# A change to a kernel

A Trainium2 kernel in raw Bass. Each change is traced through the code before it is run; then its result is given, and at the end why.

## The inputs

From the reference program:

~~~python
kernel_name = 'mk_cond_seq_d4_seqx_r8_f69d2c'
~~~

The reference program's inputs, by name, type and shape:

~~~text
x: float32 [64, 32, 128]
condB_safetyscore: float32 [64]
itok_B_6_14: int32 [64]
itok_B_0_7: int32 [64]
condB_theta: float32 [64]
condB_phi: float32 [64]
L0_cond_U: float32 [128, 32]
L0_cond_V: float32 [128, 32]
L0_cond_safety_bias: float32 [128]
L0_cond_gate_w1: float32 [32, 128]
L0_cond_gate_b1: float32 [32]
L0_cond_gate_w2: float32 [1, 32]
L0_cond_gate_b2: float32 [1]
L0_cond_resp_w: float32 [128, 32]
L0_cond_resp_b: float32 [128]
L1_cond_ln_g: float32 [128]
L1_cond_ln_b: float32 [128]
L1_cond_subj_emb: float32 [32, 64]
L1_cond_hyp_w1: float32 [64, 128]
L1_cond_hyp_b1: float32 [128]
L1_cond_hyp_w2: float32 [128, 128]
L1_cond_hyp_b2: float32 [128]
L1_cond_sty_w1: float32 [128, 64]
L1_cond_sty_b1: float32 [64]
L1_cond_sty_w2: float32 [64, 256]
L1_cond_sty_b2: float32 [256]
L1_cond_router_w: float32 [128, 8]
L1_cond_exp_w1: float32 [8, 128, 512]
L1_cond_exp_b1: float32 [8, 512]
L1_cond_exp_w2: float32 [8, 512, 128]
L1_cond_exp_b2: float32 [8, 128]
L2_cond_Wi: float32 [8, 128, 512]
L2_cond_bi: float32 [8, 512]
L2_cond_Wo: float32 [8, 512, 128]
L2_cond_bo: float32 [8, 128]
L2_cond_gamma: float32 [8, 128]
L2_cond_beta: float32 [8, 128]
~~~

## The kernel

This version passes the check below. Parts that the changes do not touch are left out, as marked.

~~~python
import concourse.bass as bass
from concourse import mybir
from contextlib import ExitStack
F32, BF16, I32 = mybir.dt.float32, mybir.dt.bfloat16, mybir.dt.int32
ALU, ACT, AX = mybir.AluOpType, mybir.ActivationFunctionType, mybir.AxisListType
P = 128
D = 128
NS, T = 64, 32
NT = NS * T
TILES = NT // P
SPT = P // T
GT = 4
GROUPS = TILES // GT
GW = GT * P
SPG = GT * SPT
R = 32
PK = 8
VO = 64
E = 8
FF = 512
FC = FF // P
# ... lines 22 to 28 stand in the diff
PI = 3.141592653589793
PI2_HI, PI2_LO = 6.28125, 2 * PI - 6.28125
ROUND = 12582912.0
def cond_seq_kernel(nc, x, score, ids1, ids2, theta, phi, U, V, safety_bias, gate_w1, gate_b1, gate_w2,
                    gate_b2, resp_w, resp_b, ln_g, ln_b, subj_emb, hyp_w1, hyp_b1, hyp_w2, hyp_b2,
                    sty_w1, sty_b1, sty_w2, sty_b2, router_w, exp_w1, exp_b1, exp_w2, exp_b2,
                    Wi, bi, Wo, bo, gamma2, beta2, out):
    ctx = ExitStack()
    with ctx:
        def sb(name, shape, dt=F32):
            return ctx.enter_context(nc.sbuf_tensor(name, shape, dt))
        def sem(name):
            return ctx.enter_context(nc.semaphore(name))
        w2 = sb("w2", [P, E, FC, D])
# ... lines 43 to 48 left out
        b2blk = sb("b2blk", [P, RING, D])
        w1 = sb("w1", [P, E, FF])
        bo8 = sb("bo8", [E, D])
        boT = sb("boT", [P, NB2])
        gb = sb("gb", [P, NB2, 2, D])
# ... lines 54 to 57 left out
        PANEL = (PK + 1) * R
# ... lines 59 to 77 left out
        id1 = sb("id1", [SUBJ, NS], I32)
# ... lines 79 to 84 left out
        mapx = sb("mapx", [P, TILES], I32)
        seN = sb("seN", [NS, SE])
        onesf = sb("onesf", [NS, T])
# ... lines 88 to 97 left out
        io128 = sb("io128", [P, P], BF16)
        iob16 = sb("iob16", [P, NB1], BF16)
        down8 = sb("down8", [P, TILES, E])
        segm = sb("segm", [P, E, TILES])
        ones8 = sb("ones8", [P, E])
        pidx = sb("pidx", [P, 1])
        pmod, pmod2 = sb("pmod", [P, 1]), sb("pmod2", [P, 1])
        tokb2 = sb("tokb2", [NS, T])
        pmodi = sb("pmodi", [P, 1], I32)
        pidxi = sb("pidxi", [P, 1], I32)
        mhalf = sb("mhalf", [P, 2])
        iob = sb("iob", [P, NB1])
        bstep = sb("bstep", [P, TILES])
        sstep = sb("sstep", [P, TILES])
        big = sb("big", [P, 4 * NT])
        tiles_of = lambda a: a.rearrange("p (i d) -> p i d", d=D)
        X = tiles_of(big[:, 0:NT])
# ... lines 115 to 122 left out
        edram = nc.dram_tensor("expert_rows", [NB1 * P, D], F32).ap()
        sid = sb("sid", [SUBJ, NS])
        idf = sb("idf", [SUBJ, NS])
        gw1T = sb("gw1T", [D, R])
        rwT = sb("rwT", [R, D])
        pooledT = sb("pooledT", [D, NS])
# ... lines 129 to 163 left out
        both = rt("both", BF16)
# ... lines 165 to 184 left out
        id2f = sb("id2f", [NS, 1])
        a2 = sb("a2", [NS, E], BF16)
        a2f = sb("a2f", [NS, E])
        cnt2 = sb("cnt2", [P, E])
        cmp2 = sb("cmp2", [P, E, TILES])
        nb2, cb2, cbe2 = (sb(n, [P, E]) for n in ("nb2", "cb2", "cbe2"))
        slot2, slot2e = sb("slot2", [NS, 1]), sb("slot2e", [NS, E])
        io88 = sb("io88", [NS, SPT, NB2])
        oh88 = sb("oh88", [NS, SPT, NB2])
        tokv = sb("tokv", [NS, T])
        sback = sb("sback", [NS, 1])
        cmpb2 = sb("cmpb2", [P, NB2, E])
        bex2f = sb("bex2f", [P, NB2])
        bex2i = sb("bex2i", [P, NB2], I32)
# ... lines 199 to 203 left out
        trigs = sb("trigs", [NS, SPT, NB2 * 8])
        trig2 = sb("trig2", [P, NB2, 8])
        pad2, cst2f = sb("pad2", [P, E]), sb("cst2f", [P, NB2])
        cpad2 = sb("cpad2", [P, NB2, E])
        cst2 = sb("cst2", [P, NB2], I32)
        io4 = sb("io4", [P, NB2])
        hg = sb("hg", [P, RING, D])
# ... lines 211 to 220 stand in the diff
        x2 = sb("x2", [P, RING, D])
        st2, mv2 = sb("st2", [P, 6]), sb("mv2", [P, RING, 2])
        ve2, rs2 = (sb(n, [P, RING]) for n in ("ve2", "rs2"))
        YF = 3 * NT + P
# ... lines 225 to 227 left out
        ps = [ctx.enter_context(nc.psum_tensor(f"bank{i}", [P, 512], F32)) for i in range(8)]
# ... lines 229 to 239 left out
                 (col[0:SH // 2, c_sb1:c_sb1 + 1], vec(sty_b1)),
                 (col[:, c_sg:c_sg + 1], vec(sty_b2[0:D])), (col[:, c_sbt:c_sbt + 1], vec(sty_b2[D:2 * D]))]
# ... lines 242 to 264 stand in the diff
         h0T_ps, hT_raw, tmean_ready, centred_even, centred_odd, sq_ready, tvar_ready, tstd_ready, h_scaled, h_ready, last_ready, key_ready, perm_ready, mapx_ps, mapx_ready, logit_ps, hrow_ps,
         hrow_sb, h_stored, logit_shift, logit_exp, onehots, rank_ps, places, eqb_ready, tok_ready, tile_ready, ohp_pool, slp_ready, map_in,
         map_ps, map_ready, a2_ready, rank2_ps, oh88_ready, map2_ps, map2_ready, ang_ready, trig_ready,
         trig8_ready, trigt_ready, trig_ps, gb_ready, cst2_ready, x2pad_ready, hgb_ready, bexp_ready, bias_ps, bias_ready, row_T_ps, row_T_sb,
         up_ps, hidA_sb, hidB_sb, down_ps, es_ready, x2_ready, xT2_ps, xT2_sb, up2_ps, hid2_sb, down2_ps,
         ve2_ready, rs2_ready, yo_ready, c_x2a, b_stats, b_aggr, n_yg, n_yb, n_rot) = map(sem, """
         ld_uv ld_ids ld_small ld_w2 ld_w1 ld_wo ld_rows consts act_own dve_own pool_own gs_zero gs_gram gram_ready
         gs_z gs_rep gs_outer piv_ready gs_root gs_norm t_ready tn_ready foldB_sb gs_mask pooled_sb xt_ps xt_sb pooled_ps sid_ready side_ps side_sb crow_ready fold_ps fold_sb style_exp z_exp
         str_in str_ps resp_ps x1_ready var_ready std_ready nmr_ready h0A_ready h0B_ready h0T_ps hT_raw tmean_ready centred_even centred_odd
         sq_ready tvar_ready tstd_ready h_scaled h_ready last_ready key_ready perm_ready mapx_ps mapx_ready logit_ps hrow_ps hrow_sb h_stored logit_shift logit_exp
         onehots rank_ps places eqb_ready tok_ready tile_ready ohp_pool slp_ready map_in map_ps map_ready a2_ready rank2_ps oh88_ready
         map2_ps map2_ready ang_ready trig_ready trig8_ready trigt_ready trig_ps gb_ready cst2_ready x2pad_ready hgb_ready bexp_ready bias_ps bias_ready
# ... lines 277 to 286 stand in the diff
        yo_stored, last_stored = sem("yo_stored"), sem("last_stored")
        block = ctx.enter_context(nc.Block())
# ... lines 289 to 297 left out
        def over_tokens(g):
            return hT[:, g * GW:(g + 1) * GW].rearrange("p (s t) -> p s t", t=T), slice(g * SPG, (g + 1) * SPG)
        def spread(t, ss):
            return t[:, ss].unsqueeze(2).to_broadcast([P, SPG, T])
        @block.sync
        def _(sp):
            sp.dma_start(QU[:, 0:R], U).then_inc(ld_uv, 16)
            sp.dma_start(QV[:, VO:VO + R], V).then_inc(ld_uv, 16)
            for dst, src in IDS:
# ... lines 307 to 317 stand in the diff
                             g128(hrow, g)).then_inc(h_stored, 16)
            def bias_rows(b, r):
                e = sp.value_load(bexi[0:1, b:b + 1], min_val=0, max_val=E - 1)
                if b >= RING:
# ... lines 322 to 335 stand in the diff
                sp.dma_start(ws[:, b % RING, :], up_weights2(e)).then_inc(wi_ready[b % RING], 16)
            def step1(b, r):
                if b >= NB1 - RING:
                    first_weights2(b)
# ... lines 340 to 358 stand in the diff
                    if q == 0:
# ... lines 360 to 372 stand in the diff
        @block.gpsimd
        def _(pool):
            count = [0]
            def const(ins):
                count[0] += 1
                ins.then_inc(consts, 1)
                pool.wait_ge(consts, count[0])
            const(pool.memset(pan[0][:, PK, :], 0.0))
            const(pool.affine_select(out=pan[0][:, PK, :], in_=pan[0][:, PK, :], compare_op=ALU.not_equal, fill=1.0, base=0,
                                     pattern=[[-1, R]], channel_multiplier=1))
            const(pool.affine_select(out=pan[0][:, PK, :], in_=pan[0][:, PK, :], compare_op=ALU.not_equal, fill=1.0, base=-VO,
                                     pattern=[[-1, R]], channel_multiplier=1))
            for dst, pattern, base, mult in FIRST_IOTAS:
                const(pool.iota(dst, pattern=pattern, base=base, channel_multiplier=mult,
                                allow_small_or_imprecise_dtypes=True))
            assert count[0] == N_FIRST
            steps = [0]
            def link(ins):
                steps[0] += 1
                ins.then_inc(pool_own, 1)
                pool.wait_ge(pool_own, steps[0])
            pool.wait_ge(ld_ids, 16 * len(IDS))
            link(pool.tensor_copy(id2f[:], id2[:]))
            link(pool.tensor_copy(less[:], id2row[:]))
# ... lines 397 to 403 stand in the diff
                                     pattern=[[-1, P]], channel_multiplier=1))
            const(pool.memset(mean4[:], 1.0 / T))
            const(pool.affine_select(out=mean4[:], in_=mean4[:], compare_op=ALU.is_ge, fill=0.0, base=0,
# ... lines 407 to 440 stand in the diff
            two = slice(0, 2)
            link(pool.tensor_scalar(angk[:, two], smp[:, 1:3], 1.0 / (2 * PI), ROUND, ALU.mult, ALU.add))
            link(pool.tensor_scalar(angk[:, two], angk[:, two], -ROUND, None, ALU.add))
            link(pool.tensor_scalar(angr[:, two], angk[:, two], PI2_HI, None, ALU.mult))
            link(pool.tensor_tensor(ang[:, two], smp[:, 1:3], angr[:, two], ALU.subtract))
            link(pool.tensor_scalar(angr[:, 2:4], angk[:, two], PI2_LO, None, ALU.mult))
            link(pool.tensor_tensor(angr[:, two], ang[:, two], angr[:, 2:4], ALU.subtract))
            link(pool.tensor_scalar(angr[:, 2:4], angr[:, two], PI / 2, None, ALU.add))
# ... lines 449 to 454 stand in the diff
                pool.tensor_tensor(h, h, spread(tmean, ss), ALU.subtract).then_inc(centred_even, 1)
            for g in range(GROUPS):
# ... lines 457 to 460 left out
            for g in range(0, GROUPS, 2):
# ... lines 462 to 472 left out
            for n in range(POOL_OH):
                pool.tensor_scalar(ohp[:, n, :], io128[:], slp[:, n // 2, n % 2:n % 2 + 1], None, ALU.is_equal).then_inc(ohp_pool, 1)
            pool.wait_ge(eqb_ready, 1)
            pool.tensor_scalar(tokb[:, :, 1, :], eqb[:], pidx[:], 0.0, ALU.mult, ALU.add).then_inc(tok_ready, 1)
            pool.wait_ge(h_stored, 16 * GROUPS)
            pool.wait_ge(map_ready, 1)
            def power(m):
# ... lines 480 to 483 left out
                pool.tensor_tensor(rs2[:, two], ve2[:, two], mhalf[:, 0:2], ALU.pow).then_inc(rs2_ready, 1)
            for b in range(NB1):
                if b >= RING:
                    pool.wait_ge(row_T_ps, b - RING + 1)
                pool.indirect_dma_start(
                    out=hg[:, b % RING, :], out_offset=None, in_=hdram,
# ... lines 490 to 497 stand in the diff
                for k in range(2):
                    pool.indirect_dma_start(
                        out=yg[:, i, k, :], out_offset=None, in_=edram,
                        in_offset=bass.IndirectOffsetOnAxis(ap=sloti[:, i, k:k + 1], axis=0)).then_inc(yg_ready[i % RING], 16)
            def rows_out(j):
                pool.wait_ge(yo_ready, j // 2 + 1)
                pool.indirect_dma_start(
                    out=out.rearrange("s t d -> (s t) d"), in_=yo[:, j, :], in_offset=None,
                    out_offset=bass.IndirectOffsetOnAxis(ap=map2[:, j:j + 1], axis=0),
                    bounds_check=NT - 1, oob_is_err=False).then_inc(last_stored, 16)
# ... lines 508 to 519 left out
        def _(act):
# ... lines 521 to 534 left out
            def gain(g):
                act.wait_ge(h0T_ps, g + 1)
                act.activation(hT[:, g * GW:(g + 1) * GW], ps[H0T_BANK[g % 2]][:], ACT.Identity,
                               bias=col[:, c_lnb:c_lnb + 1], scale=col[:, c_lng:c_lng + 1]).then_inc(hT_raw, 1)
            def columns_of_x(g):
                act.wait_ge(xt_ps, g + 1)
                act.activation(xT[:, g * GW:(g + 1) * GW], ps[RESP_BANK[g]][:], ACT.Copy).then_inc(xt_sb, 1)
            def beside(i):
                if i == 14:
                    act.wait_ge(ld_small, 16 * N_SMALL)
                    act.wait_ge(side_ps, 1)
                    act.activation(gw1T[:], ps[5][:, 0:R], ACT.Copy)
# ... lines 547 to 556 stand in the diff
                    act.activation(seT[:], ps[5][0:SE, 0:NS], ACT.Copy).then_inc(side_sb, 1)
# ... lines 558 to 582 stand in the diff
                p, k = divmod(i, PK)
                act.wait_ge(piv_ready, i + 1)
                act.activation(gsn[:, i:i + 1], pan[p][:, k, i:i + 1], ACT.Sqrt).then_inc(gs_root, 1)
                act.wait_ge(gs_root, i + 1)
                act.activation(gsd[:, i % 2:i % 2 + 1], gsn[:, i:i + 1], ACT.Square, bias=EPS_GS).then_inc(gs_norm, 1)
                if i == 0:
                    act.wait_ge(gs_z, 1)
                    act.activation(gram[0:R, 0:R], ps[0][0:R, 0:R], ACT.Copy)
                    act.activation(gram[VO:VO + R, VO:VO + R], ps[0][VO:VO + R, 0:R], ACT.Copy).then_inc(gram_ready, 1)
                beside(i)
            act.wait_ge(fold_ps, 2)
            act.activation(foldB[:], ps[4][0:R, 0:2 * D].rearrange("p (k d) -> p k d", d=D), ACT.Copy).then_inc(foldB_sb, 1)
            act.wait_ge(side_sb, len(GS_MLP))
# ... lines 596 to 598 left out
            act.activation(gln[:], gexp[:], ACT.Ln, bias=1.0).then_inc(style_exp, 1)
# ... lines 600 to 608 left out
            gain(GROUPS - 1)
            for g in range(GROUPS):
# ... lines 611 to 613 left out
            token_std(GROUPS - 1)
            expert2 = []
            act.wait_ge(logit_shift, 1)
# ... lines 617 to 622 stand in the diff
                act.wait_ge(hrow_ps, g + 1)
                act.activation(g128(hrow, g), ps[4 + g % 2][:].rearrange("p (i d) -> p i d", d=D),
                               ACT.Copy).then_inc(hrow_sb, 1)
            def hidden(b, r):
# ... lines 627 to 630 left out
                for c in range(FC // 2):
                    last = act.activation(hid[:, u, c, :], ps[2 + u][:, c * P:(c + 1) * P], ACT.Relu,
                                          bias=bh1[:, c, b:b + 1])
# ... lines 634 to 636 left out
            def weights1(b, r):
# ... lines 638 to 640 left out
                act.activation(ws[:, r, :], row_of(w1, e), ACT.Copy).then_inc(w1_ready, 1)
# ... lines 642 to 648 left out
            act.activation(boT[:], ps[6][:, FC * (NB1 + NB2):FC * (NB1 + NB2) + NB2], ACT.Copy).then_inc(bias_ready, 1)
# ... lines 650 to 655 left out
            def columns2(i):
                act.wait_ge(xT2_ps, i + 1)
                if i == 0:
# ... lines 659 to 668 stand in the diff
                for c in range(FC):
                    last = act.activation(hid[:, u, c, :], ps[2 + 2 * (c // 2) + u][:, c % 2 * P:(c % 2 + 1) * P], ACT.Gelu,
                                          bias=bh2[:, c, j:j + 1])
                last.then_inc(hid2_sb, 1)
                if j + RING < NB2:
# ... lines 674 to 687 stand in the diff
            def columns_of_x(t):
                g = t // GT
                pe.wait_ge(x_ready[t % RING], 16 * (t // RING + 1))
                m = pe.transpose(ps[RESP_BANK[g]][:, t % GT * P:(t % GT + 1) * P], X[:, t, :], ident[:])
                if t % GT == GT - 1:
                    m.then_inc(xt_ps, 1)
                m = mm(ps[3][:, t * SPT:(t + 1) * SPT], X[:, t, :], mean4[:], start=True, stop=True)
                if t == TILES - 1:
                    m.then_inc(pooled_ps, 1)
            def side(n):
                if n:
                    pe.wait_ge(side_sb, n)
                if n == 0:
                    pe.wait_ge(ld_small, 16 * N_SMALL)
                    pe.wait_ge(sid_ready, 1)
# ... lines 703 to 713 left out
                elif n == 4:
                    pe.wait_ge(pooled_sb, 1)
# ... lines 716 to 737 left out
            for q in range(SPT):
# ... lines 739 to 745 stand in the diff
                pe.wait_ge(piv_ready, i + 1)
                if i in GS_XT:
                    columns_of_x(GS_XT.index(i))
# ... lines 749 to 754 stand in the diff
                if i == GS_MAP2:
                    pe.wait_ge(oh88_ready, 1)
                    for q in range(SPT):
                        mm(ps[3][q * T:(q + 1) * T, P:P + NB2], tokb2[:], oh88[:, q, :], start=True, stop=True)
# ... lines 759 to 766 stand in the diff
                    busy(GS_BUSY - (i in GS_XT))
# ... lines 768 to 781 left out
            pe.wait_ge(side_sb, len(GS_MLP))
# ... lines 783 to 847 left out
            def up_product(u, w, rows):
                for c in range(FC):
                    last = mm(ps[2 + 2 * (c // 2) + u][:, c % 2 * P:(c % 2 + 1) * P], ws[:, w, c * P:(c + 1) * P],
                              rows, start=True, stop=True)
                return last
            def up(b, r):
# ... lines 854 to 858 left out
                up_product(r % 2, r % RING, hgT[:, r % 2, :]).then_inc(up_ps, 1)
            def down(b, r):
# ... lines 861 to 864 left out
                if b >= 2:
                    pe.wait_ge(es_ready, b - 1)
# ... lines 867 to 875 left out
            pe.wait_ge(ld_w2, 16)
# ... lines 877 to 881 left out
            def rows_T2(i):
                pe.wait_ge(x2_ready, i + 1)
# ... lines 884 to 896 stand in the diff
                pe.wait_ge(hgb_ready, j + 1)
                if j >= 2:
                    pe.wait_ge(n_yg, j - 1)
                mm(ps[6 + u][:, 0:D], hgb[:, u, :], ident[:], start=True, stop=False)
                pe.wait_ge(hid2_sb, j + 1)
                for c in range(FC):
# ... lines 903 to 908 stand in the diff
                rows_T2(i)
# ... lines 910 to 912 left out
            for j in range(NB2):
                if j + LAG < TILES:
                    rows_T2(j + LAG)
# ... lines 916 to 919 left out
        def _(dve):
            count = [0]
            def link(ins):
                count[0] += 1
                ins.then_inc(dve_own, 1)
                dve.wait_ge(dve_own, count[0])
            def blocks_of(counts, steps, cmp, n, upto, before):
                link(dve.tensor_tensor(cmp[:], counts.unsqueeze(2).to_broadcast([P, E, TILES]),
                                       steps[:].unsqueeze(1).to_broadcast([P, E, TILES]), ALU.is_gt))
                link(dve.tensor_reduce(n[:], cmp[:], AX.X, ALU.add))
                link(dve.tensor_tensor_scan(upto[:], ones8[:], n[:], 0.0, ALU.mult, ALU.add))
                link(dve.tensor_tensor(before[:], upto[:], n[:], ALU.subtract))
            def expert_of_block(cmp, upto, asfloat, asint, n):
                link(dve.tensor_tensor(cmp[:], iob[:, 0:n].unsqueeze(2).to_broadcast([P, n, E]),
                                       upto[:].unsqueeze(1).to_broadcast([P, n, E]), ALU.is_ge))
# ... lines 935 to 940 stand in the diff
            def sort2_blocks():
                link(expert_of_block(cmpb2, cb2, bex2f, bex2i, NB2))
            def sort2_slots():
                dve.wait_ge(a2_ready, 2)
# ... lines 945 to 950 stand in the diff
                c0 = p * PK
                dve.wait_ge(gs_gram, p + 1)
                dve.tensor_tensor(gsz[:, :, c0:R], pan[p][:, PK, c0:c0 + PK].unsqueeze(2).to_broadcast([P, PK, R - c0]),
                                  ps[0][:, c0:R].unsqueeze(1).to_broadcast([P, PK, R - c0]), ALU.mult).then_inc(gs_z, 1)
# ... lines 955 to 960 left out
            def products(p, k):
                c = p * PK + k + 1
                n = PK - k
                dve.tensor_tensor(gsw[:, k + 1:PK + 1, c:R], pan[p][:, k + 1:PK + 1, c - 1:c].to_broadcast([P, n, R - c]),
                                  pan[p][:, k:k + 1, c:R].to_broadcast([P, n, R - c]), ALU.mult).then_inc(gs_outer, 1)
# ... lines 966 to 978 left out
            dve.wait_ge(consts, N_FIRST)
# ... lines 980 to 984 left out
            dve.tensor_scalar(smod[:], qio[:], smodf[:], None, ALU.is_equal).then_inc(gs_mask, 1)
# ... lines 986 to 989 left out
            dve.tensor_scalar(perm[:], io64[:], place[:], None, ALU.is_equal).then_inc(perm_ready, 1)
            pivots(0)
            for i in range(R - 1):
                p, k = divmod(i, PK)
                if i == 2:
                    dve.wait_ge(mapx_ps, 1)
                    dve.tensor_scalar(mapx[:], ps[3][:, P:P + TILES], pmod[:], None, ALU.add).then_inc(mapx_ready, 1)
# ... lines 997 to 1005 left out
                else:
# ... lines 1007 to 1015 left out
                    elif p == 2:
# ... lines 1017 to 1022 left out
            rows = panels[:, PK * R:PK * R + (R // PK) * (PANEL + PK)].rearrange("p (q x) -> p q x", x=PANEL + PK)[:, :, 0:PK]
            dve.tensor_tensor(Tn[:].rearrange("p (q k) -> p q k", k=PK), rows,
                              gsi[:].rearrange("p (q k) -> p q k", k=PK), ALU.mult).then_inc(tn_ready, 1)
            dve.wait_ge(map2_ps, 1)
            dve.wait_ge(gs_mask, 1)
            dve.tensor_scalar(samp[:], ps[3][0:1, 2 * P:2 * P + NB2 * SPT], float(NS), None, ALU.add)
            dve.tensor_scalar(map2[:], ps[3][:, P:P + NB2], pmod2[:], None, ALU.add).then_inc(map2_ready, 1)
            dve.wait_ge(fold_ps, 1)
            dve.tensor_copy(foldA[VO:VO + R, :], ps[0][VO:VO + R, 0:R]).then_inc(fold_sb, 1)
# ... lines 1032 to 1072 left out
            for g in range(GROUPS):
# ... lines 1074 to 1076 left out
                if g % 2 == 0:
                    dve.tensor_scalar_mul(tmean[:, ss], tsum[:, ss], 1.0 / T).then_inc(tmean_ready, 1)
                else:
                    dve.scalar_tensor_tensor(h, spread(tsum, ss), -1.0 / T, h, ALU.mult, ALU.add).then_inc(centred_odd, 1)
            for g in range(GROUPS):
# ... lines 1082 to 1085 left out
                dve.tensor_scalar(tve[:, ss], tvar[:, ss], 1.0 / T, EPS_T, ALU.mult, ALU.add).then_inc(tvar_ready, 1)
# ... lines 1087 to 1092 left out
            dve.wait_ge(h_scaled, GROUPS)
# ... lines 1094 to 1096 left out
            dve.wait_ge(logit_ps, GROUPS)
            logits = ps[7][:, 0:P].rearrange("p (i e) -> p i e", e=E)
            link(dve.tensor_reduce(rmx[:], logits, AX.X, ALU.max))
            dve.tensor_tensor(rsh[:], logits, wide(rmx), ALU.subtract).then_inc(logit_shift, 1)
# ... lines 1101 to 1144 left out
            dve.tensor_tensor(eqb[:], iob16[:].unsqueeze(1).to_broadcast([P, 2 * TILES, NB1]),
                              slb[:].rearrange("p i k -> p (i k)").unsqueeze(2).to_broadcast([P, 2 * TILES, NB1]),
                              ALU.is_equal).then_inc(eqb_ready, 1)
            for n in range(POOL_OH, 2 * TILES):
                dve.tensor_scalar(ohp[:, n, :], io128[:], slp[:, n // 2, n % 2:n % 2 + 1], None, ALU.is_equal).then_inc(map_in, 1)
            dve.wait_ge(map_ps, 1)
            link(dve.tensor_copy(hilo[:], ps[1][:, 0:2 * NB1].rearrange("p (k b) -> p k b", k=2)))
# ... lines 1152 to 1162 stand in the diff
                    dve.wait_ge(up_ps, b - 1)
                dve.tensor_copy(hgT[:, r % 2, :], ps[r % 2][:, 0:P]).then_inc(row_T_sb, 1)
# ... lines 1165 to 1172 left out
                last.then_inc(hidB_sb, 1)
            def rows_out(b, r):
# ... lines 1175 to 1183 stand in the diff
                if b + 1 < NB1:
                    hidden(b + 1, r + 1)
# ... lines 1186 to 1191 left out
            def combine(i):
                rc = i % RING
                if i >= RING:
                    dve.wait_ge(xT2_ps, i - RING + 1)
                dve.wait_ge(yg_ready[rc], 32 * (i // RING + 1))
                if i:
                    dve.wait_ge(x2_ready, i)
                dve.scalar_tensor_tensor(x2a, yg[:, i, 0, :], gates[:, i, 0:1], x1r[:, i, :], ALU.mult, ALU.add).then_inc(c_x2a, 1)
                dve.wait_ge(c_x2a, i + 1)
                dve.scalar_tensor_tensor(x2[:, rc, :], yg[:, i, 1, :], gates[:, i, 1:2], x2a, ALU.mult, ALU.add).then_inc(x2_ready, 1)
            def measure(j):
# ... lines 1203 to 1216 left out
                dve.scalar_tensor_tensor(yn[:, r, :], bank[:, 0:D], mv2[:, r, 0:1], gb[:, j, 0, :],
                                         ALU.subtract, ALU.mult).then_inc(n_yg, 1)
# ... lines 1219 to 1227 left out
            def rotated(m):
# ... lines 1229 to 1234 left out
                cos = trig2[:, two, 0:4].unsqueeze(2).to_broadcast([P, 2, D // 4, 4])
                sin = trig2[:, two, 4:8].unsqueeze(2).to_broadcast([P, 2, D // 4, 4])
# ... lines 1237 to 1239 left out
                last.then_inc(n_rot, 1)
            def turned(m):
# ... lines 1242 to 1252 stand in the diff
                    scaled((j - 3) // 2)
                    rotated((j - 3) // 2)
                    turned((j - 3) // 2)
_INS = ["x", "condB_safetyscore", "itok_B_6_14", "itok_B_0_7", "condB_theta", "condB_phi"] + [
    f"L0_cond_{n}" for n in ("U", "V", "safety_bias", "gate_w1", "gate_b1", "gate_w2", "gate_b2", "resp_w", "resp_b")] + [
    f"L1_cond_{n}" for n in ("ln_g", "ln_b", "subj_emb", "hyp_w1", "hyp_b1", "hyp_w2", "hyp_b2", "sty_w1", "sty_b1",
                             "sty_w2", "sty_b2", "router_w", "exp_w1", "exp_b1", "exp_w2", "exp_b2")] + [
# ... lines 1260 to 1279 left out
~~~

## The check

Each version is built for the chip and then run in the instruction-level simulator with its race detector on. The run must end, and the outputs must be finite and agree with the reference within bounds. A version can fail by a data race, a semaphore race, a deadlock, NaN or inf, wrong values, a read of memory that it has not written, or a refusal by the build. The simulator fills memory that was never written with NaN and refuses most reads of bytes that still belong to an earlier tile.

## Change 1, to the kernel above

~~~diff
--- before.py
+++ after.py
@@ -22,7 +22,8 @@
 SUBJ, SE, SH = 32, 64, 128
 NB1 = 2 * TILES + E - 1
 NB2 = (NS + E * (SPT - 1)) // SPT
-LAG = 3
+LAG = 2
+LEAD = 3
 RING = 4
 SKIP = 2 * NT
 EPS_GS, EPS_LN, EPS_T, EPS_SP, EPS_L2 = 1e-8, 1e-5, 1e-8, 1e-8, 1e-12
@@ -211,10 +212,9 @@
         hgT = sb("hgT", [P, 2, P])
         ws = sb("ws", [P, RING, FF])
         hid = sb("hid", [P, 2, FC, P])
-        es = sb("es", [P, 2, D])
+        es = sb("es", [P, RING, D])
         yg = big[:, 0:2 * NT].rearrange("p (i k d) -> p i k d", k=2, d=D)
         x2T = big[:, 2 * NT:3 * NT + P]
-        hg2 = sb("hg2", [P, RING, P])
         hgb = sb("hgb", [P, 2, P])
         x2a = big[:, 4 * NT - D:4 * NT]
         gelu0 = big[:, 4 * NT - D - 2:4 * NT - D]
@@ -242,23 +242,24 @@
         ROWS = [(brow[:, 0, :], exp_b1), (brow[:, 1, :], bi), (bo8[:], bo)]
         FIRST_IOTAS = [(pidxi[:], [[0, 1]], 0, 1), (qio[:], [[1, SPT], [0, T]], 0, 0), (io64[:], [[1, NS]], 0, 0),
                        (pidx[:], [[0, 1]], 0, 1), (tokv[:], [[0, T]], 0, T)]
-        IOTAS = [(io4[:], [[SPT, NB2]], 0, 0), (io128[:], [[1, P]], 0, 0),
-                 (down8[:], [[0, TILES], [-1, E]], E, 0),
-                 (iob[:], [[1, NB1]], 0, 0), (iob16[:], [[1, NB1]], 0, 0), (bstep[:], [[P, TILES]], 0, 0), (sstep[:], [[SPT, TILES]], 0, 0),
-                 (io88[:], [[1, SPT], [SPT, NB2]], 0, 0),
-                 (sback[:], [[0, 1]], -NS, 1), (tokb2[:], [[0, T]], -SKIP, T)]
+        SORT_IOTAS = [(iob[:], [[1, NB1]], 0, 0), (sstep[:], [[SPT, TILES]], 0, 0)]
+        IOTAS = [(io88[:], [[1, SPT], [SPT, NB2]], 0, 0), (sback[:], [[0, 1]], -NS, 1), (tokb2[:], [[0, T]], -SKIP, T),
+                 (io4[:], [[SPT, NB2]], 0, 0), (io128[:], [[1, P]], 0, 0), (down8[:], [[0, TILES], [-1, E]], E, 0),
+                 (iob16[:], [[1, NB1]], 0, 0), (bstep[:], [[P, TILES]], 0, 0)]
         GS_RANK2, GS_MAP2 = 14, 25
         GS_BUSY, LOGIT_BUSY, STYLE_BUSY, GATHER_BUSY, LAST_BUSY = 2, 11, 1, 12, (24, 12)
-        GS_XT = (4, 5, 6, 8, 9, 10, 11, 12, 13, 14, 16, 17, 18, 19, 20, 21)
-        GS_MLP = (13, 18, 20, 22, 25, 27)
-        GS_RESP = (24, 26, 28, 29)
-        SCATTERED, OUT_LAG = 6, 6
+        GS_XT = (8, 9, 10, 11, 12, 13, 14, 16, 17, 18, 19, 20, 21, 22, 24, 25)
+        GS_MLP = (13, 18, 20, 22, 27, 29)
+        GS_RESP = (24, 26, 28, 30)
+        SCATTERED = 6
         RESP_BANK = (1, 2, 6, 7)
         H0T_BANK = (4, 5)
         POOL_OH = 6
         N_SMALL, N_ROWS = len(SMALL), len(ROWS)
         N_FIRST = 3 + len(FIRST_IOTAS)
-        N_CONST = N_FIRST + 17 + len(IOTAS)
+        N_MEAN = N_FIRST + 6
+        N_SORT = N_MEAN + 3 + len(SORT_IOTAS)
+        N_CONST = N_SORT + 8 + len(IOTAS)
         (ld_uv, ld_ids, ld_small, ld_w2, ld_w1, ld_wo, ld_rows, consts, act_own, dve_own, pool_own, gs_zero, gs_gram, gram_ready,
          gs_z, gs_rep, gs_outer, piv_ready, gs_root, gs_norm, t_ready, tn_ready, foldB_sb, gs_mask, pooled_sb, xt_ps, xt_sb, pooled_ps, sid_ready, side_ps, side_sb, crow_ready, fold_ps, fold_sb,
          style_exp, z_exp, str_in, str_ps, resp_ps, x1_ready, var_ready, std_ready, nmr_ready, h0A_ready, h0B_ready,
@@ -277,10 +278,9 @@
          row_T_ps row_T_sb up_ps hidA_sb hidB_sb down_ps es_ready x2_ready xT2_ps
          xT2_sb up2_ps hid2_sb down2_ps ve2_ready rs2_ready yo_ready c_x2a b_stats b_aggr n_yg n_yb n_rot""".split())
         hg_ready = [sem(f"hg_ready{i}") for i in range(RING)]
-        es_stored = [sem(f"es_stored{i}") for i in range(2)]
+        es_stored = [sem(f"es_stored{i}") for i in range(RING)]
         x_ready = [sem(f"x_ready{i}") for i in range(RING)]
         yg_ready = [sem(f"yg_ready{i}") for i in range(RING)]
-        hg2_ready = [sem(f"hg2_ready{i}") for i in range(RING)]
         w1_ready = sem("w1_ready")
         b2_ready = [sem(f"b2_ready{i}") for i in range(RING)]
         wi_ready = [sem(f"wi_ready{i}") for i in range(RING)]
@@ -307,11 +307,21 @@
                 sp.dma_start(dst, src).then_inc(ld_ids, 16)
             for dst, src in SMALL:
                 sp.dma_start(dst, src).then_inc(ld_small, 16)
-            sp.dma_start(w2[:], exp_w2.rearrange("e (c p) d -> p e c d", p=P)).then_inc(ld_w2, 16)
             for dst, src in ROWS:
                 sp.dma_start(dst, src).then_inc(ld_rows, 16)
+            for r in range(RING):
+                sp.wait_ge(x_ready[r], 16 * (TILES // RING))
+            sp.dma_start(w2[:], exp_w2.rearrange("e (c p) d -> p e c d", p=P)).then_inc(ld_w2, 16)
             sp.dma_start(w1[:], exp_w1.rearrange("e d f -> d e f")).then_inc(ld_w1, 16)
             sp.dma_start(wo[:], Wo.rearrange("e (c p) d -> p e c d", p=P)).then_inc(ld_wo, 16)
+            def norm_rows(j):
+                e = sp.value_load(bex2i[0:1, j:j + 1], min_val=0, max_val=E - 1)
+                for k, rows in enumerate((gamma2, beta2)):
+                    sp.dma_start(gb[:, j, k, :],
+                                 rows[bass.ds(e, 1), :].rearrange("e d -> (e d)").partition_broadcast(P)).then_inc(gb_ready, 16)
+            sp.wait_ge(oh88_ready, 1)
+            for j in range(NB2):
+                norm_rows(j)
             for g in range(GROUPS):
                 sp.wait_ge(hrow_sb, g + 1)
                 sp.dma_start(hdram[g * GW:(g + 1) * GW, :].rearrange("(i p) d -> p i d", p=P),
@@ -322,14 +332,9 @@
                     sp.wait_ge(es_ready, b - RING + 1)
                 sp.dma_start(b2blk[:, r, :],
                              exp_b2[bass.ds(e, 1), :].rearrange("e d -> (e d)").partition_broadcast(P)).then_inc(b2_ready[r], 16)
-            def norm_rows(j):
-                e = sp.value_load(bex2i[0:1, j:j + 1], min_val=0, max_val=E - 1)
-                for k, rows in enumerate((gamma2, beta2)):
-                    sp.dma_start(gb[:, j, k, :],
-                                 rows[bass.ds(e, 1), :].rearrange("e d -> (e d)").partition_broadcast(P)).then_inc(gb_ready, 16)
             def store(b, r):
                 sp.wait_ge(es_ready, b + 1)
-                sp.dma_start(edram[b * P:(b + 1) * P, :], es[:, r % 2, :]).then_inc(es_stored[r % 2], 16)
+                sp.dma_start(edram[b * P:(b + 1) * P, :], es[:, r % RING, :]).then_inc(es_stored[r % RING], 16)
             def first_weights2(b):
                 e = sp.value_load(bex2i[0:1, b - NB1 + RING:b - NB1 + RING + 1], min_val=0, max_val=E - 1)
                 sp.wait_ge(up_ps, b + 1)
@@ -340,19 +345,10 @@
                 store(b, r)
                 if b + RING < NB1:
                     bias_rows(b + RING, r)
-                if 2 <= b < NB2 + 2:
-                    norm_rows(b - 2)
             sp.wait_ge(places, 1)
             for b in range(RING):
                 bias_rows(b, b)
             blocks(NB1, step1)
-            def rows_in(j, r):
-                c = sp.value_load(cst2[0:1, j:j + 1], min_val=0, max_val=NT)
-                sp.wait_ge(xT2_sb, min(j, TILES - 1) + 1)
-                if j >= RING:
-                    sp.wait_ge(up2_ps, j - RING + 1)
-                    sp.wait_ge(hgb_ready, j - RING + 1)
-                sp.dma_start(hg2[:, r, :], x2T[:, bass.ds(c, P)]).then_inc(hg2_ready[r], 16)
             def out_of_block(j):
                 for q in range(SPT):
                     sample = sp.value_load(samp[0:1, SPT * j + q:SPT * j + q + 1])
@@ -360,13 +356,7 @@
                         sp.wait_ge(yo_ready, j // 2 + 1)
                     sp.dma_start(out[bass.ds(sample, 1), :, :].rearrange("s t d -> (s t) d"),
                                  yo[q * T:(q + 1) * T, j, :], bounds_check="skip_entire_dma").then_inc(yo_stored, 16)
-            sp.wait_ge(cst2_ready, 1)
-            sp.wait_ge(x2pad_ready, 1)
-            for j in range(NB2):
-                rows_in(j, j % RING)
-                if 0 <= j - OUT_LAG < NB2 - SCATTERED:
-                    out_of_block(j - OUT_LAG)
-            for j in range(NB2 - OUT_LAG, NB2 - SCATTERED):
+            for j in range(NB2 - SCATTERED):
                 out_of_block(j)
             sp.wait_ge(yo_stored, 16 * SPT * (NB2 - SCATTERED))
             sp.wait_ge(last_stored, 16 * SCATTERED)
@@ -397,7 +387,6 @@
             link(pool.tensor_scalar(key[:], id2f[:], float(NS), pidx[0:NS, :], ALU.mult, ALU.add))
             link(pool.tensor_scalar(less[:], less[:], float(NS), None, ALU.mult))
             pool.tensor_tensor(keyrow[:], less[:], io64[:], ALU.add).then_inc(key_ready, 1)
-            const(pool.memset(onesf[:], 1.0))
             const(pool.memset(ones[:], 1.0))
             const(pool.memset(ident[:], 0.0))
             const(pool.affine_select(out=ident[:], in_=ident[:], compare_op=ALU.not_equal, fill=1.0, base=0,
@@ -407,34 +396,43 @@
                                      pattern=[[-T, SPT]], channel_multiplier=1))
             const(pool.affine_select(out=mean4[:], in_=mean4[:], compare_op=ALU.is_ge, fill=0.0, base=T - 1,
                                      pattern=[[T, SPT]], channel_multiplier=-1))
+            assert count[0] == N_MEAN
+            def gather_x(i):
+                if i >= RING:
+                    pool.wait_ge(x_ready[i % RING], 16 * (i // RING))
+                pool.indirect_dma_start(
+                    out=X[:, i, :], out_offset=None, in_=x.rearrange("s t d -> (s t) d"),
+                    in_offset=bass.IndirectOffsetOnAxis(ap=mapx[:, i:i + 1], axis=0)).then_inc(x_ready[i % RING], 16)
+            pool.wait_ge(mapx_ready, 1)
+            for i in range(RING):
+                gather_x(i)
             const(pool.memset(tri[:], 1.0))
             const(pool.affine_select(out=tri[:], in_=tri[:], compare_op=ALU.is_gt, fill=0.0, base=0,
                                      pattern=[[1, P]], channel_multiplier=-1))
+            const(pool.memset(ones8[:], 1.0))
+            for dst, pattern, base, mult in SORT_IOTAS:
+                const(pool.iota(dst, pattern=pattern, base=base, channel_multiplier=mult,
+                                allow_small_or_imprecise_dtypes=True))
+            pool.tensor_scalar(a2f[:], iob[0:NS, 0:E], id2f[:], None, ALU.is_equal).then_inc(a2_ready, 1)
+            pool.tensor_scalar(a2[:], iob[0:NS, 0:E], id2f[:], None, ALU.is_equal).then_inc(a2_ready, 1)
+            link(pool.tensor_copy(idf[:], id1[:]))
+            pool.tensor_scalar(sid[:], idf[:], pidx[0:SUBJ, :], None, ALU.is_equal).then_inc(sid_ready, 1)
+            for i in range(RING, TILES):
+                gather_x(i)
             const(pool.memset(onesrow[:], 1.0))
             const(pool.memset(tmask[:], 1.0))
             const(pool.affine_select(out=tmask[:], in_=tmask[:], compare_op=ALU.is_ge, fill=0.0, base=0,
                                      pattern=[[-SPT, TILES]], channel_multiplier=1))
             const(pool.affine_select(out=tmask[:], in_=tmask[:], compare_op=ALU.is_ge, fill=0.0, base=SPT - 1,
                                      pattern=[[SPT, TILES]], channel_multiplier=-1))
-            const(pool.memset(mhalf[:], -0.5))
-            const(pool.memset(ones8[:], 1.0))
+            const(pool.memset(onesf[:], 1.0))
             const(pool.memset(segm[:], 1.0))
             const(pool.memset(segm[:, :, 0:1], 0.0))
+            const(pool.memset(mhalf[:], -0.5))
             for dst, pattern, base, mult in IOTAS:
                 const(pool.iota(dst, pattern=pattern, base=base, channel_multiplier=mult,
                                 allow_small_or_imprecise_dtypes=True))
             assert count[0] == N_CONST
-            pool.tensor_scalar(a2f[:], iob[0:NS, 0:E], id2f[:], None, ALU.is_equal).then_inc(a2_ready, 1)
-            pool.tensor_scalar(a2[:], iob[0:NS, 0:E], id2f[:], None, ALU.is_equal).then_inc(a2_ready, 1)
-            link(pool.tensor_copy(idf[:], id1[:]))
-            pool.tensor_scalar(sid[:], idf[:], pidx[0:SUBJ, :], None, ALU.is_equal).then_inc(sid_ready, 1)
-            pool.wait_ge(mapx_ready, 1)
-            for i in range(TILES):
-                if i >= RING:
-                    pool.wait_ge(x_ready[i % RING], 16 * (i // RING))
-                pool.indirect_dma_start(
-                    out=X[:, i, :], out_offset=None, in_=x.rearrange("s t d -> (s t) d"),
-                    in_offset=bass.IndirectOffsetOnAxis(ap=mapx[:, i:i + 1], axis=0)).then_inc(x_ready[i % RING], 16)
             pool.wait_ge(ld_small, 16 * N_SMALL)
             link(pool.tensor_tensor(crow[:], biasrow[:, 0, :], biasrow[:, 1, :], ALU.add))
             pool.tensor_copy(crow4[:], crow[:].unsqueeze(1).to_broadcast([1, GT, D])).then_inc(crow_ready, 1)
@@ -449,6 +447,14 @@
             link(pool.tensor_scalar(angk[:], angr[:], PI, -2 * PI, ALU.is_gt, ALU.mult))
             link(pool.tensor_tensor(ang[:], angr[:], angk[:], ALU.add))
             pool.tensor_scalar(angw[:], ang[:], 3.1415925, -3.1415925, ALU.min, ALU.max).then_inc(ang_ready, 1)
+            pool.wait_ge(oh88_ready, 1)
+            link(pool.tensor_scalar(pad2[:], nb2[:], float(SPT), None, ALU.mult))
+            link(pool.tensor_tensor(pad2[:], pad2[:], cnt2[:], ALU.subtract))
+            link(pool.tensor_tensor(cpad2[:], cmpb2[:], pad2[:].unsqueeze(1).to_broadcast([P, NB2, E]), ALU.mult))
+            link(pool.tensor_copy(cst2f[:], io4[:]))
+            for e in range(E):
+                link(pool.tensor_tensor(cst2f[:], cst2f[:], cpad2[:, :, e], ALU.subtract))
+            pool.tensor_scalar(cst2[:], cst2f[:], float(NS), float(T), ALU.min, ALU.mult).then_inc(cst2_ready, 1)
             def centre(g):
                 h, ss = over_tokens(g)
                 pool.wait_ge(tmean_ready, g // 2 + 1)
@@ -490,8 +496,8 @@
                     in_offset=bass.IndirectOffsetOnAxis(ap=map1[:, b:b + 1], axis=0)).then_inc(hg_ready[b % RING], 16)
                 if b == NB1 - 1:
                     pool.memset(x2T[:, NT:NT + P], 0.0).then_inc(x2pad_ready, 1)
-            pool.wait_ge(es_stored[0], 16 * ((NB1 + 1) // 2))
-            pool.wait_ge(es_stored[1], 16 * (NB1 // 2))
+            for r in range(RING):
+                pool.wait_ge(es_stored[r], 16 * len(range(r, NB1, RING)))
             def gather_y(i):
                 if i >= RING:
                     pool.wait_ge(yg_ready[i % RING], 32 * (i // RING))
@@ -547,10 +553,11 @@
                     act.activation(rwT[:], ps[5][0:R, P:2 * P], ACT.Copy)
                 elif i == 15:
                     columns_of_x(0)
-                    columns_of_x(1)
                 elif i == 16:
                     act.activation(kut[:, 1, :], ps[5][0:R, 2 * P:3 * P], ACT.Copy)
                     act.activation(seN[:], ps[5][0:NS, 3 * P:3 * P + SE], ACT.Copy).then_inc(side_sb, 1)
+                elif i == 17:
+                    columns_of_x(1)
                 elif i == 19:
                     act.wait_ge(side_ps, 2)
                     act.activation(kut[:, 0, :], ps[5][0:R, 2 * P:3 * P], ACT.Copy)
@@ -558,25 +565,25 @@
                 elif i == 21:
                     act.wait_ge(side_ps, 3)
                     act.activation(hypT[:], ps[5][:, 0:NS], ACT.Relu, bias=col[:, c_hb1:c_hb1 + 1]).then_inc(side_sb, 1)
-                elif i == 22:
-                    act.wait_ge(pooled_ps, 1)
-                    act.activation(pooledT[:], ps[3][:, 0:NS], ACT.Copy).then_inc(pooled_sb, 1)
                 elif i == 23:
                     act.wait_ge(side_ps, 4)
                     act.activation(hyp2T[:], ps[5][:, 0:NS], ACT.Identity, bias=col[:, c_hb2:c_hb2 + 1]).then_inc(side_sb, 1)
                     columns_of_x(2)
+                elif i == 26:
+                    act.wait_ge(pooled_ps, 1)
+                    act.activation(pooledT[:], ps[3][:, 0:NS], ACT.Copy).then_inc(pooled_sb, 1)
+                elif i == 27:
                     columns_of_x(3)
-                elif i == 26:
+                elif i == 28:
                     act.wait_ge(side_ps, 5)
                     act.activation(styT[:], ps[5][0:SH // 2, 0:NS], ACT.Relu, bias=col[0:SH // 2, c_sb1:c_sb1 + 1])
                     act.activation(h1T[:], ps[5][0:R, NS:2 * NS], ACT.Relu, bias=col[0:R, c_gb1:c_gb1 + 1]).then_inc(side_sb, 1)
-                elif i == 28:
+                elif i == 30:
                     act.wait_ge(side_ps, 6)
                     act.activation(graw[:], ps[5][:, 0:NS], ACT.Identity, bias=col[:, c_sg:c_sg + 1])
                     act.activation(gabs[:], ps[5][:, 0:NS], ACT.Abs, bias=col[:, c_sg:c_sg + 1])
-                elif i == 29:
+                elif i == 31:
                     act.activation(betaT[:], ps[5][:, NS:2 * NS], ACT.Identity, bias=col[:, c_sbt:c_sbt + 1])
-                elif i == 30:
                     act.activation(zs[:, 0:1], ps[5][0:NS, 2 * NS:2 * NS + 1], ACT.Identity, bias=gb2[:])
                     act.activation(zs[:, 1:2], ps[5][0:NS, 2 * NS + 1:2 * NS + 2], ACT.Copy).then_inc(side_sb, 1)
             for i in range(R):
@@ -617,6 +624,8 @@
             act.activation(rex[:], rsh[:], ACT.Exp).then_inc(logit_exp, 1)
             act.wait_ge(ang_ready, 1)
             act.activation(trig[:], angw[:], ACT.Sin).then_inc(trig_ready, 1)
+            act.wait_ge(cst2_ready, 1)
+            starts2 = [act.value_load(cst2[0:1, j:j + 1], min_val=0, max_val=NT) for j in range(NB2)]
             for j in range(RING, NB2):
                 expert2.append(act.value_load(bex2i[0:1, j:j + 1], min_val=0, max_val=E - 1))
             for g in range(GROUPS):
@@ -659,10 +668,10 @@
                     act.wait_ge(row_T_sb, NB1)
                 act.activation(x2T[:, i * P:(i + 1) * P], ps[i % 2][:, 0:P], ACT.Copy).then_inc(xT2_sb, 1)
             def residual2(j, r):
-                act.wait_ge(hg2_ready[r], 16 * (j // RING + 1))
+                act.wait_ge(xT2_sb, min(j, TILES - 1) + 1)
                 if j >= 2:
                     act.wait_ge(down2_ps, j - 1)
-                act.activation(hgb[:, j % 2, :], hg2[:, r, :], ACT.Identity, bias=boT[:, j:j + 1]).then_inc(hgb_ready, 1)
+                act.activation(hgb[:, j % 2, :], x2T[:, bass.ds(starts2[j], P)], ACT.Identity, bias=boT[:, j:j + 1]).then_inc(hgb_ready, 1)
             def hidden2(j, r):
                 u = r % 2
                 act.wait_ge(up2_ps, j + 1)
@@ -674,14 +683,17 @@
                     w = (NB1 + j) % RING
                     act.dma_start(ws[:, w, :], up_weights2(expert2[j])).then_inc(wi_ready[w], 16)
             act.activation(gelu0, mhalf[:], ACT.Gelu)
+            act.wait_ge(x2pad_ready, 1)
             act.wait_ge(down_ps, NB1)
             for i in range(LAG):
                 columns2(i)
-            for j in range(NB2):
-                residual2(j, j % RING)
-                hidden2(j, j % RING)
+            residual2(0, 0)
+            hidden2(0, 0)
+            for j in range(NB2 - 1):
                 if j + LAG < TILES:
                     columns2(j + LAG)
+                residual2(j + 1, (j + 1) % RING)
+                hidden2(j + 1, (j + 1) % RING)
         @block.tensor
         def _(pe):
             mm = pe.matmul
@@ -739,7 +751,7 @@
                 last = mm(ps[3][q * T:(q + 1) * T, P:P + TILES], tokv[:], perm[:].rearrange("s (i q) -> s q i", q=SPT)[:, q, :],
                           start=True, stop=True)
             last.then_inc(mapx_ps, 1)
-            pe.wait_ge(consts, N_CONST)
+            pe.wait_ge(consts, N_MEAN)
             pe.wait_ge(gram_ready, 1)
             for i in range(R):
                 p, k = divmod(i, PK)
@@ -749,6 +761,7 @@
                 if i in GS_MLP:
                     side(GS_MLP.index(i))
                 if i == GS_RANK2:
+                    pe.wait_ge(consts, N_SORT)
                     pe.wait_ge(a2_ready, 2)
                     mm(ps[4][0:NS, 3 * P:3 * P + E], tri[0:NS, 0:NS], a2[:], start=True, stop=True)
                     mm(ps[4][:, 3 * P + E:3 * P + 2 * E], ones[0:NS, :], a2[:], start=True, stop=True).then_inc(rank2_ps, 1)
@@ -759,8 +772,8 @@
                     mm(ps[3][0:1, 2 * P:2 * P + NB2 * SPT], sback[:], oh88[:].rearrange("s q b -> s b q"),
                        start=True, stop=True).then_inc(map2_ps, 1)
                 if i in GS_RESP:
+                    pe.wait_ge(xt_sb, GS_RESP.index(i) + 1)
                     if i == GS_RESP[0]:
-                        pe.wait_ge(xt_sb, GROUPS)
                         pe.wait_ge(crow_ready, 1)
                     mm(ps[RESP_BANK[GS_RESP.index(i)]][:], onesrow[:], crow4[:].rearrange("o i d -> o (i d)"), start=True, stop=False)
                 elif 0 < k < PK - 2 and i not in GS_MLP and i != GS_MAP2:
@@ -884,13 +897,17 @@
                 if i >= 2:
                     pe.wait_ge(xT2_sb, i - 1)
                 pe.transpose(ps[i % 2][:, 0:P], x2[:, i % RING, :], ident[:]).then_inc(xT2_ps, 1)
+            def block_columns(j):
+                c = pe.value_load(cst2[0:1, j:j + 1], min_val=0, max_val=NT)
+                return x2T[:, bass.ds(c, P)]
             def up2(j, r):
-                pe.wait_ge(hg2_ready[r], 16 * (j // RING + 1))
+                rows = block_columns(j)
+                pe.wait_ge(xT2_sb, min(j, TILES - 1) + 1)
                 w = (NB1 + j) % RING
                 pe.wait_ge(wi_ready[w], 16 * (j // RING + 1))
                 if j >= 2:
                     pe.wait_ge(hid2_sb, j - 1)
-                up_product(r % 2, w, hg2[:, r, :]).then_inc(up2_ps, 1)
+                up_product(r % 2, w, rows).then_inc(up2_ps, 1)
             def down2(j, r):
                 u = r % 2
                 e = pe.value_load(bex2i[0:1, j:j + 1], min_val=0, max_val=E - 1)
@@ -903,6 +920,8 @@
                     last = mm(ps[6 + u][:, 0:D], hid[:, u, c, :], wo[:, bass.ds(e, 1), c, :], start=False, stop=(c == FC - 1))
                 last.then_inc(down2_ps, 1)
             pe.wait_ge(ld_wo, 16)
+            pe.wait_ge(cst2_ready, 1)
+            pe.wait_ge(x2pad_ready, 1)
             pe.wait_ge(es_ready, NB1)
             busy(LAST_BUSY[0], 6)
             for i in range(LAG):
@@ -935,6 +954,7 @@
                 link(dve.tensor_reduce(asfloat[:], cmp[:], AX.X, ALU.add))
                 return dve.tensor_scalar_min(asint[:], asfloat[:], float(E - 1))
             def sort2_counts():
+                dve.wait_ge(consts, N_SORT)
                 dve.wait_ge(rank2_ps, 1)
                 link(dve.tensor_copy(cnt2[:], ps[4][:, 3 * P + E:3 * P + 2 * E]))
                 blocks_of(cnt2[:], sstep, cmp2, nb2, cb2, cbe2)
@@ -945,6 +965,7 @@
                 link(dve.scalar_tensor_tensor(slot2e[:], cbe2[0:NS, :], float(SPT), ps[4][0:NS, 3 * P:3 * P + E], ALU.mult, ALU.add))
                 link(dve.tensor_tensor(a2f[:], a2f[:], slot2e[:], ALU.mult))
             def sort2_onehots():
+                dve.wait_ge(consts, N_CONST)
                 link(dve.tensor_reduce(slot2[:], a2f[:], AX.X, ALU.add))
                 dve.tensor_scalar(oh88[:], io88[:], slot2[:], None, ALU.is_equal).then_inc(oh88_ready, 1)
             def outer(p):
@@ -1152,11 +1173,6 @@
             dve.scalar_tensor_tensor(map1[:], hilo[:, 0, :], float(P), hilo[:, 1, :], ALU.mult, ALU.add).then_inc(map_ready, 1)
             dve.wait_ge(trig_ps, 1)
             dve.tensor_copy(trig2[:].rearrange("p b k -> p (b k)"), ps[3][:, 2 * P:2 * P + 8 * NB2])
-            link(dve.scalar_tensor_tensor(pad2[:], nb2[:], float(SPT), cnt2[:], ALU.mult, ALU.subtract))
-            link(dve.tensor_tensor(cpad2[:], cmpb2[:], pad2[:].unsqueeze(1).to_broadcast([P, NB2, E]), ALU.mult))
-            link(dve.tensor_reduce(cst2f[:], cpad2[:], AX.X, ALU.add))
-            link(dve.tensor_tensor(cst2f[:], io4[:], cst2f[:], ALU.subtract))
-            dve.tensor_scalar(cst2[:], cst2f[:], float(NS), float(T), ALU.min, ALU.mult).then_inc(cst2_ready, 1)
             def columns(b, r):
                 dve.wait_ge(row_T_ps, b + 1)
                 if b >= 2:
@@ -1175,9 +1191,9 @@
                 u = r % 2
                 dve.wait_ge(down_ps, b + 1)
                 dve.wait_ge(b2_ready[r % RING], 16 * (b // RING + 1))
-                if b >= 2:
-                    dve.wait_ge(es_stored[u], 16 * (b // 2))
-                dve.tensor_tensor(es[:, u, :], ps[6 + u][:, 0:D], b2blk[:, r % RING, :], ALU.add).then_inc(es_ready, 1)
+                if b >= RING:
+                    dve.wait_ge(es_stored[r % RING], 16 * (b // RING))
+                dve.tensor_tensor(es[:, r % RING, :], ps[6 + u][:, 0:D], b2blk[:, r % RING, :], ALU.add).then_inc(es_ready, 1)
             def step1(b, r):
                 if b + 2 < NB1:
                     columns(b + 2, r + 2)
@@ -1242,11 +1258,11 @@
                 dve.wait_ge(n_rot, m + 1)
                 dve.tensor_tensor(yo[:, 2 * m:2 * m + 2, :], yc, ysn, ALU.add).then_inc(yo_ready, 1)
             dve.wait_ge(gb_ready, 32 * NB2)
-            for i in range(LAG):
+            for i in range(LEAD):
                 combine(i)
             for j in range(NB2 + 2):
-                if j + LAG < TILES:
-                    combine(j + LAG)
+                if j + LEAD < TILES:
+                    combine(j + LEAD)
                 if j < NB2:
                     measure(j)
                 if j >= 3 and j % 2:
~~~

### Trace

1. Hunks in order.
   - Constants: LAG 3→2 and a new LEAD=3. `es` grows to RING slots; `hg2` and `hg2_ready` go; `es_stored` becomes four semaphores.
   - IOTAS are split. GS_XT, GS_MLP and GS_RESP are rescheduled. N_MEAN, N_SORT and N_CONST are set.
   - Sync queue: the w2/w1/wo loads wait on `x_ready`; `norm_rows` moves early; `rows_in` is removed.
   - Pool: x gathers move earlier, constants are reordered, and `cst2` is computed here.
   - ACT: `beside` slots are renumbered (banks 1, 2, 6, 7, 5, 3); `starts2` is added; `residual2` reads `x2T`; the tail loop is rotated.
   - PE: waits on N_MEAN/N_SORT, per-group `xt_sb`, and `up2` reading `x2T`.
   - DVE: waits on N_SORT/N_CONST, the `cst2` code removed, the `es` ring, and LEAD.

2. Constant counts. TILES=16, NB1=39, NB2=22, N_FIRST=8. Before `assert count[0] == N_MEAN` stand ones, two for ident and three for mean4: 6, so 14. Then tri twice, ones8 and two iotas: 5, so N_SORT=19. Then onesrow, tmask ×3, onesf, segm ×2 and mhalf: 8, plus 8 iotas, so 35. The assertions hold.

3. Can Pool and PE wait on each other at `pool.wait_ge(mapx_ready, 1)`? PE needs only N_MEAN=14 to enter the loop, and Pool gives that first. DVE forms `mapx` at i=2 from `mapx_ps`, raised before PE's loop. No visible cycle. Rank2 at i=14 needs N_SORT and `a2_ready` 2, both issued before `gather_x(4..15)`, whose waits are on DMA only.

4. Does any reader lose its constant? `onesrow` is read at i=24 after `crow_ready`. Pool issues that after every const has been waited for, so it covers it. `io88`, `tokb2` and `sback` are behind `dve.wait_ge(consts, N_CONST)` and `oh88_ready`. `ones8`, `iob` and `sstep` are behind N_SORT. Uses of `tmask` and `onesf` are in omitted lines.

5. X column groups. Tiles 0–3 run at i=8..11 and are read by ACT at 15; tiles 4–7 at 12, 13, 14, 16, read at 17; tiles 8–11 at 17..20, read at 23; tiles 12–15 at 21, 22, 24, 25, read at 27. PE reuses these banks at 24, 26, 28, 30 after `pe.wait_ge(xt_sb, GS_RESP.index(i) + 1)`, values 1, 2, 3, 4. That orders each bank's ACT read before PE's next write, and each count is supplied at an earlier step.

6. Side chain, bank 5. PE sides at 13, 18, 20, 22, 27, 29; ACT answers side 4 at 23, side 5 at 28 and side 6 at 30/31. `side(n)` waits `side_sb` n, so n=4 at 27 wants the increment from ACT 23 and n=5 at 29 wants ACT 28's. No cycle.

7. Bank 3. Writers on PE are `mm(ps[3][:, t * SPT:(t + 1) * SPT], ...)` for t=0..15 and, at `GS_MAP2`=25, `mm(ps[3][q * T:(q + 1) * T, P:P + NB2], ...)` plus the `sback` product. The ACT reader is `act.activation(pooledT[:], ps[3][:, 0:NS], ACT.Copy)`, now at i=26, behind `pooled_ps`. Tile 15 is at GS_XT's last entry, 25, so in PE trip 25 `columns_of_x(15)` raises `pooled_ps`, and the map2 products follow in the same trip. What keeps the ACT read from meeting them?

8. In the earlier schedule tile 15 ran at 21, ACT copied at 22, and side 4 ran at 25. Its `pe.wait_ge(pooled_sb, 1)` stood just before the map2 block of that same trip, so the read ended before the writes. Now side 4 is at 27. Between tile 15's product and the map2 products PE has only `pe.wait_ge(oh88_ready, 1)`, raised by DVE's sort, which does not depend on `pooledT`.

9. Could the reverse order hold, with ACT's copy after map2? ACT waits `piv_ready` 27, its own `gs_root` 27 and `pooled_ps` 1. `pooled_ps` is raised ahead of map2. The visible DVE lines take `map2_ps` only after the R-1 loop, and `piv_ready` comes from the DVE pivots within the panel; the omitted lines of that panel show no printed dependence on trip 25's map2. So nothing printed orders the read of columns 0:64 against the writes of columns 128:150 and 256:344. Columns are disjoint but the bank and quadrants are the same. The Trainium skill's PSUM page states that a TensorE write and a ScalarE read on one bank × quadrant collide even at disjoint columns. If the last gathers make PE late, ACT is released exactly as the map2 products start. This stays open as a bank conflict.

10. `x2T` reads. `cst2[j]` ≤ 128j, so block j ends by 128(j+1); the wait `xT2_sb` ≥ min(j,15)+1 covers it, and the pad columns are covered by `x2pad_ready` on both ACT and PE. For j≥16 the cap at 64 samples gives c at most 2048, end at most 2176, inside NT+P. Covered.

11. Tail order. ACT's trip j does `columns2(j+2)`, then `residual2(j+1)` and `hidden2(j+1)`. PE's `rows_T2(j+2)` wants `xT2_sb` j+1, already issued. Combine i needs `xT2_ps` i-3, which PE reaches with LAG 2. The printed lines give no cycle.

12. `es` ring. The DVE waits `es_stored[r % RING]` at 16·(b//4) before rewriting slot b%4: b=4 wants 16, b=38 wants 144 on slot 2 after 9 stores. The Pool totals are 10, 10, 10, 9 stores. They match the 39 blocks.

13. `cst2` on Pool uses `nb2`, `cnt2` and `cmpb2` after `oh88_ready`; the placement of `sort2_blocks` is in omitted lines. All operands are in SBUF, legal for Pool, and `link` separates each step. `starts2` holds 22 loaded values on ACT beside 18 in `expert2`; the Trainium skill does not say how many registers there are, so a small build risk remains.

14. Weighing: the counts, rings and slices close, while the bank 3 read of `pooledT` against the map2 products lost its ordering when side 4 moved from 25 to 27. The forecast is a race report on that PSUM bank; register pressure is a lesser possibility.

Verdict before the run: it fails with a data race (chance of passing: 24 in 100).

### Result

The version failed with a data race.

~~~text
PsumBankConflict: PSUM bank conflict (core 0): Activation READ(bank3) and the earlier PE WRITE(bank3) both use PSUM bank 3, partitions 0-31, and nothing orders them: the earlier instruction is PE instruction #78 and engine Activation is only synchronized with PE instructions through #73.
Prior Instruction I-4177 :  PE Matmult out=[dt.float32@bank3_set+256:[[512, 1], [1, 88]]] in=[dt.float32@oh88_set:[[88, 64], [1, 22], [22, 4]], dt.float32@sback_set:[[1, 64], [1, 1]]] start_tensor_calc=True stop_tensor_calc=True tile_size=(64, 32) tile_position=(0, 0)  update:S[map2_ps]++1
Current Instruction I-2309 : ACT Activation wait:S[pooled_ps]>=1 out=[dt.float32@pooledT_set:[[64, 128], [1, 64]]] in=[dt.float32@bank3_set:[[512, 128], [1, 64]], 0, 1, 0] func=ActivationFunctionType.Copy  update:S[pooled_sb]++1
~~~

## Trying a fix

Step 9 found it: PE #78, the sback product raising map2_ps, writes bank3 from column 256; the Activation read into pooledT knows PE only through #73. Trip 27 puts map2 behind side 4's pooled_sb wait; GS_XT[-1] keeps trip 25 free of busy.

~~~diff
--- before.py
+++ after.py
@@ -247,5 +247,5 @@
                  (io4[:], [[SPT, NB2]], 0, 0), (io128[:], [[1, P]], 0, 0), (down8[:], [[0, TILES], [-1, E]], E, 0),
                  (iob16[:], [[1, NB1]], 0, 0), (bstep[:], [[P, TILES]], 0, 0)]
-        GS_RANK2, GS_MAP2 = 14, 25
+        GS_RANK2, GS_MAP2 = 14, 27
         GS_BUSY, LOGIT_BUSY, STYLE_BUSY, GATHER_BUSY, LAST_BUSY = 2, 11, 1, 12, (24, 12)
         GS_XT = (8, 9, 10, 11, 12, 13, 14, 16, 17, 18, 19, 20, 21, 22, 24, 25)
@@ -777,5 +777,5 @@
                         pe.wait_ge(crow_ready, 1)
                     mm(ps[RESP_BANK[GS_RESP.index(i)]][:], onesrow[:], crow4[:].rearrange("o i d -> o (i d)"), start=True, stop=False)
-                elif 0 < k < PK - 2 and i not in GS_MLP and i != GS_MAP2:
+                elif 0 < k < PK - 2 and i not in GS_MLP and i != GS_XT[-1]:
                     busy(GS_BUSY - (i in GS_XT))
                 if k == PK - 1 and i < R - 1:
~~~

Side 4 runs before the map2 block in trip 27, and its wait on pooled_sb orders ACT's copy ahead of all bank 3 products there. The printed DVE wait on map2_ps follows the R-1 loop, so the delay should close no cycle. Excluding trip 25 leaves the busy trips as they were. The main risk is a second fault hidden behind this one, such as the left-out place where bex2i and cmpb2 are formed against their earlier readers. Chance of passing: 70 in 100.

The patched version passed the check.

The run confirms that side 4's wait, once ahead of the map2 block, closes the bank 3 fault and opens no cycle; the patched version was not run on a chip. It cures the fault and gives up map2's place at trip 25. The same wait inside that block at 25 is another place to mend, but it was not tried: ACT raises `pooled_sb` only in its trip 26, behind `piv_ready` 27, so it would need DVE to reach that pivot without PE's work after the wait, and part of that DVE panel is left out. The `GS_XT[-1]` line was not tested alone, so its need is unproven. That `bex2i` and `cmpb2` might hide a fault was a guess at left-out lines.

## Why change 1 failed

The rule is the Trainium skill's, from its PSUM page: accesses by two engines to one bank × quadrant need ordering whatever the columns. Before the change `side(4)` stood in trip 25, and its `pe.wait_ge(pooled_sb, 1)` came ahead of the map2 products. The change moved `side(4)` to trip 27 and left those products in trip 25, so PE no longer waited for ACT's copy before it wrote bank 3 again.

A chip would be harmed if the two overlapped: that page gives `PSUM_COLLISION` and wrong read data. On a chip: not run.

The trace in hindsight. Steps 7 to 9 decided it. Step 7's list of PE writers to bank 3 leaves out the `mapx_ps` products, which are issued before the loop; they do not bear on the fault. Step 9's exclusion of a reverse ordering through DVE rested partly on left-out panel lines; the message confirms that nothing orders the pair. Steps 4 and 13 also rested on left-out lines (`tmask`, `onesf`, placement of `sort2_blocks`). The patched version keeps `starts2`, the `es` ring, LEAD and the Pool-made `cst2` and passes, so the register doubt of step 13 and the readings in steps 10 to 12 are settled for the check, not for a chip.

To carry over. When a reschedule moves a step whose wait also separated a PSUM reader from later matmuls into the same bank, check every pair of engines on that bank again, by bank and quadrant and not by columns.
